# A change to a kernel

A Trainium2 kernel in raw Bass. Each change is traced through the code before it is run; then its result is given, and at the end why.

## The inputs

From the reference program:

~~~python
kernel_name = 'mk_xattn_seq_d4_seqx_r8_3a2d96'
~~~

The reference program's inputs, by name, type and shape:

~~~text
x: float32 [8, 100, 128]
ctx_1024: float32 [8, 1444, 128]
mask_Bx1xSxS2_bf0: bool [8, 1, 100, 1444]
L0_xattn_wq: float32 [128, 128]
L0_xattn_wk: float32 [128, 128]
L0_xattn_wv: float32 [128, 128]
L0_xattn_wo: float32 [128, 128]
L0_xattn_bo: float32 [128]
L0_xattn_gq: float32 [128]
L0_xattn_gkv: float32 [128]
L1_xattn_Wq: float32 [128, 128]
L1_xattn_bq: float32 [128]
L1_xattn_Wk: float32 [128, 128]
L1_xattn_bk: float32 [128]
L1_xattn_Wv: float32 [128, 128]
L1_xattn_bv: float32 [128]
L1_xattn_Wo: float32 [128, 128]
L1_xattn_bo: float32 [128]
L1_xattn_gamma: float32 [128]
L1_xattn_beta: float32 [128]
L2_xattn_Wq: float32 [128, 128]
L2_xattn_bq: float32 [128]
L2_xattn_Wk: float32 [128, 128]
L2_xattn_bk: float32 [128]
L2_xattn_Wv: float32 [128, 128]
L2_xattn_bv: float32 [128]
L2_xattn_W1: float32 [512, 128]
L2_xattn_b1: float32 [512]
L2_xattn_W2: float32 [128, 512]
L2_xattn_b2: float32 [128]
L2_xattn_ln_g: float32 [128]
L2_xattn_ln_b: float32 [128]
L3_xattn_Wq: float32 [128, 128]
L3_xattn_bq: float32 [128]
L3_xattn_Wk: float32 [128, 128]
L3_xattn_bk: float32 [128]
L3_xattn_Wv: float32 [128, 128]
L3_xattn_bv: float32 [128]
L3_xattn_ln_gamma: float32 [128]
L3_xattn_ln_beta: float32 [128]
~~~

## The kernel

This version passes the check below. Parts that the changes do not touch are left out, as marked.

~~~python
from contextlib import ExitStack
import numpy as np
import concourse.bass as bass
from concourse import mybir
F32 = mybir.dt.float32
F16 = mybir.dt.float16
BF16 = mybir.dt.bfloat16
U8 = mybir.dt.uint8
I32 = mybir.dt.int32
ALU = mybir.AluOpType
ACT = mybir.ActivationFunctionType
AX = mybir.AxisListType.X
B, S, D = 8, 100, 128
KEYS = 1444
H, DH = 16, 8
T, HT = 4, 4
QW = HT * S
FF = 512
NCH = 12
LONG = KEYS - (KEYS // NCH) * NCH
ROWS = [KEYS // NCH + (c < LONG) for c in range(NCH)]
COL = [sum(ROWS[:c]) for c in range(NCH + 1)]
SPANS = [(0, 4, ROWS[0]), (4, NCH, ROWS[4])]
GROUPS = [range(0, 4), range(4, 8), range(8, 12)]
SCALE = float(DH) ** -0.5
MASKED = [-30000.0, -1e30]
VW = 2 * (DH + 1)
PAIRS = H // 2
PR, SR, RING = 10, 3, 4
PARTS = 96
TWO_ONES = float(np.ones(2, np.float16).view(np.float32)[0])
ROW = {n: i for i, n in enumerate(
    ["gq", "bo0", "bv1", "bo1", "g1", "b1", "bv2", "g2", "b2", "ff2", "bv3", "g3", "b3"])}
COLC = {n: i for i, n in enumerate(["gkv", "bk1", "bk2", "bk3", "bq2", "ffb0", "ffb1", "ffb2", "ffb3"])}
NG = [3, 3, 0, 3]
STEPS = [T * NCH, T * NCH, 0, T * NCH]
EPS = [1e-6, 1e-5, 1e-5, 1e-6]
NSTEP = NCH * T
AT = {"ct0": 0, "ct1": 3, "ct2": 6, "O": 7, "k0": 9, "k1": 12, "OT": 13, "k2": 15, "wo": 16, "xT": 17, "q": 19,
      "v0": 22, "v1": 24, "v2": 26, "mk0": 28, "mk1": 30, "mk2": 32, "scale": 30, "mt0": 36, "mt1": 37, "mn": 41}
AT2 = {"cx": 4, "kqv": 7, "s0": 17, "s1": 19, "s2": 21, "s3": 23, "e0": 27, "e1": 28, "e2": 29, "e3": 30,
       "pt0": 31, "pt1": 33, "pt2": 34, "pt3": 35, "a": 42, "o": 44, "out": 45}
AT2_FF = {"out": 0, "scale": 13, "at": 18, "h": 23, "w2": 29}
HOLD = {"smax": 1.6, "k": 3.0, "v": 2.0, "ct": 2.0, "O": 2.8, "q": 2.6, "xT": 1.6, "mt": 2.6, "mn": 1.6, "OT": 1.8,
        "wo": 1.8, "mk": 2.0, "cx": 1.8, "kqv": 3.0, "s": 1.8, "pt": 1.8, "a": 1.8, "o": 3.0, "at": 1.8, "h": 6.0, "w": 1.8,
        "flag": 2.0}
TOGETHER = 4
VALUES_AT = [j // TOGETHER * TOGETHER + TOGETHER + SR - 1 for j in range(NSTEP)]
LEAD = 13
ACC_AT = 3
class Unit:
    def __init__(self, layer, batch):
        self.L, self.batch = layer, batch
        self.par = batch % 2
        self.third = (B * (layer if layer < 2 else 2) + batch) % 3
    def rows_of(self, tile):
        return tile[:, self.batch, :]
def build(nc, ctx_in, ctxT_in, x_in, mask_in, w_qkv, w_o, w_1, w_2, rows_in, cols_in, bq_in, which_in, headmask_in, heads_in,
          ident_in, causal_in, out):
    with ExitStack() as es:
        def sb(name, shape, dt=F32):
            return es.enter_context(nc.sbuf_tensor(name, shape, dt))
        def psum(name, banks=1):
            return es.enter_context(nc.psum_tensor(name, [128, 512 * banks], F32))
        wq = sb("wq", [128, 4, T, PARTS])
        wk = sb("wk", [128, 4, D])
        wv = sb("wv", [128, 4, D])
        wk16 = sb("wk16", [128, 2, 4, D], F16)
        wv16 = sb("wv16", [128, 2, 4, D], F16)
        wo = sb("wo", [128, 2, D])
        w1 = sb("w1", [128, FF])
        w2 = sb("w2", [128, FF // 128, D])
        rows = sb("rows", [S, len(ROW), D])
        cols = sb("cols", [128, len(COLC)])
        bq = sb("bq", [32 + T, 4, PARTS])
        bq16 = sb("bq16", [32 + T, 4, PARTS], F16)
        which = sb("which", [32 + T, QW + 1])
        which16 = sb("which16", [32 + T, QW], F16)
        headmask = sb("headmask", [PARTS, HT + 1])
        headmask16 = sb("headmask16", [PARTS, HT], F16)
        ident = sb("ident", [128, 128])
        ident16 = sb("ident16", [128, 128], F16)
        identb = sb("identb", [128, 128], BF16)
        masked_by = sb("masked_by", [128, 2, 128], BF16)
        causal = sb("causal", [S, S])
        heads = sb("heads", [128, H])
        bq2 = sb("bq2", [128, 1])
        half = sb("half", [128, NCH])
        ones = sb("ones", [128, 1])
        anymask = sb("anymask", [128, B * S * KEYS // 128], U8)
        maskcount = sb("maskcount", [128, 1])
        maskflag = sb("maskflag", [1, 1], I32)
        xall = sb("xall", [S, B, D])
        ssqx = sb("ssqx", [S, B])
        rinvx = sb("rinvx", [S, B])
        mask8 = sb("mask8", [S, KEYS], U8)
        maskb = sb("maskb", [S, KEYS], BF16)
        maskmax = sb("maskmax", [128, 2, NCH, S], BF16)
        maskexp = sb("maskexp", [128, 2, NCH, S], BF16)
        nat = sb("nat", [128, NCH, D])
        sq = sb("sq", [128, NCH, D])
        ssq = sb("ssq", [128, NCH])
        rinv = sb("rinv", [128, NCH])
        ctf = sb("ctf", [128, KEYS])
        ct = sb("ct", [128, 2, 2, KEYS], F16)
        kp = sb("kp", [128, 2, KEYS], F16)
        krep = sb("krep", [PARTS + 1, 2, T, KEYS], F16)
        vx = sb("vx", [128, 2, NCH * PAIRS, VW])
        xT = sb("xT", [128, S])
        qh = sb("qh", [PARTS, T, S], F16)
        qs = sb("qs", [PARTS, T, S], F16)
        qx = sb("qx", [PARTS + 1, 3, T, HT, S], F16)
        mx = sb("mx", [128, 2, T * QW], F16)
        mneg = sb("mneg", [S, H], F16)
        mrow = sb("mrow", [H, S], F16)
        probs = sb("probs", [128, PR, QW])
        osb = sb("osb", [128, QW])
        osum = sb("osum", [S, 2, H])
        oatt = sb("oatt", [S, 2, D])
        oT = sb("oT", [128, S])
        y = sb("y", [S, 2, D])
        squared = sb("squared", [S, 2, D])
        mv = sb("mv", [S, 2, 2])
        vare = sb("vare", [S, 2])
        rstd = sb("rstd", [S, 2])
        xn = sb("xn", [S, 2, D])
        cx2 = sb("cx2", [128, 2, S])
        k2 = sb("k2", [128, 2, S])
        v2 = sb("v2", [S, H, DH + 1])
        kq16 = sb("kq16", [128, 2, 2, S], F16)
        kbd2 = sb("kbd2", [128, 2, H, S], F16)
        heads16 = sb("heads16", [128, H], F16)
        osb2 = sb("osb2", [128, QW])
        sc2 = sb("sc2", [S, H, S])
        max2 = sb("max2", [S, H])
        pT2 = sb("pT2", [S, H, S])
        att2 = sb("att2", [S, D])
        aT2 = sb("aT2", [128, S])
        hT = sb("hT", [128, FF // 128, S])
        outsb = sb("outsb", [S, D])
        kept = nc.dram_tensor("kept", (2, 128, 2, KEYS), F16, kind="Internal").ap()
        sexp = [psum(f"sexp{i}") for i in range(SR)]
        acc = psum("acc")
        ring = [psum(f"ring{i}") for i in range(RING)]
        G = NG
        one, no2 = [1, 1, 0, 1], [1, 1, 0, 0]
        PER = {
            "ctx_loaded": [32, 16, 0, 16], "row_power": [1, 0, 0, 0], "ctx_normal": [1, 0, 0, 0],
            "ct_filled": [3, 0, 0, 0], "ct_read": [3, 0, 0, 0], "ct_high": G, "ct_low": G, "k_filled": G, "k_high": G, "k_lo": G,
            "xT_filled": one, "xT_ready": one, "q_filled": one, "q_high": one,
            "q_parts": one, "q_spread": one, "v_filled": G, "v_ready": G,
            "mask_loaded": [0, 16, 0, 0], "mask_copied": [0, 3, 0, 0], "mk_filled": [0, 3, 0, 0],
            "mask_ready": [0, 3, 0, 0], "maskexp_in": [0, 32, 0, 0],
            "smax_ready": STEPS, "smax_used": STEPS, "mt_filled": [2, 2, 0, 2],
            "m_ready": [2, 2, 0, 2], "mn_filled": one, "mrow_ready": one, "mrow_in": [16, 16, 0, 16],
            "sexp_ready": STEPS, "probs_ready": STEPS, "pv_done": STEPS,
            "acc_copied": one, "o_filled": one, "o_read": one, "o_normal": [0, 1, 0, 0], "oT_filled": no2,
            "oT_ready": no2, "wo_filled": no2, "wo_read": no2,
            "var_ready": [0, 1, 0, 1], "rstd_ready": [0, 1, 0, 1], "x_next": no2, "out_ready": [0, 0, 0, 1],
            "out_sent": [0, 0, 0, 16],
            "own_power": [1, 0, 0, 0], "squares_ready": [1, 0, 0, 0], "own_o": [1, 1, 0, 3], "own_y": [0, 1, 0, 0],
            "own_ln": [0, 4, 0, 4], "own_rinv": [1, 0, 0, 0],
        }
        for g in range(3):
            PER[f"krep_in{g}"] = [16 * 3 * bool(n) for n in NG]
            PER[f"k_kept{g}"] = [16 * bool(n) for n in NG]
        for name, per in {"cx2_in": 16, "cx2_filled": 1, "cx2_read": 1, "kqv2_filled": 1, "kqv2_read": 1,
                          "kq2_high": 1, "kq2_low": 1, "kbd2_ready": 1, "s2_filled": 4, "s2_read": 4, "max2_ready": 4, "less2_ready": 4,
                          "exp2_ready": 4, "pt2_filled": 4, "pt2_read": 4, "a2_filled": 1, "a2_read": 1, "o2_filled": 1, "o2_read": 1,
                          "var2_ready": 1, "rstd2_ready": 1, "att2_ready": 1, "at2_filled": 1, "at2_read": 1,
                          "h2_filled": 1, "h2_read": 4, "w2_filled": 1, "w2_read": 1, "x2_next": 1, "own_2": 7}.items():
            PER[name] = [0, 0, per, 0]
        setup_names = ["const_in", "pool_ready", "ones_ready", "acc_zero", "wk_ready", "x_ready", "rest_ready", "x_power", "x_root", "setup",
                       "mask_in_all", "mask_counted", "flag_filled", "flag_ready"]
        sem = {name: es.enter_context(nc.semaphore(name)) for name in list(PER) + setup_names}
        READ = {"xT": ("xT_ready", 1), "q": ("q_parts", 1), "mn": ("mrow_ready", 1), "O": ("o_read", 1),
                "mt0": ("m_ready", 1), "mt1": ("m_ready", 2), "OT": ("oT_ready", 1), "wo": ("wo_read", 1), "cx2": ("cx2_read", 1), "kqv2": ("kqv2_read", 1),
                "a2": ("a2_read", 1), "o2": ("o2_read", 1), "at2": ("at2_read", 1), "h2": ("h2_read", 4), "w2": ("w2_read", 1)}
        for t in range(T):
            READ[f"s2{t}"] = ("s2_read", t + 1)
            READ[f"pt2{t}"] = ("pt2_read", t + 1)
        for g in range(3):
            READ[f"ct{g}"] = ("ct_read", g + 1)
            READ[f"k{g}"] = ("k_lo", g + 1)
            READ[f"v{g}"] = ("v_ready", g + 1)
            READ[f"mk{g}"] = ("mask_ready", g + 1)
        def at(name, u, k):
            return sem[name], max(B * sum(PER[name][:u.L]) + PER[name][u.L] * u.batch + k, 0)
        def groups():
            return [(list(g), COL[g[0]], COL[g[-1] + 1] - COL[g[0]], ROWS[g[0]]) for g in GROUPS]
        def chunk(c):
            return COL[c], ROWS[c]
        def tile_of(j):
            return divmod(j, T)
        def max_tile(s, j):
            u, i = (s.top, j + LEAD) if j + LEAD < NSTEP else (s.prep, j + LEAD - NSTEP)
            return (u, i) if u is not None else None
        def other_products(s, n, j):
            prep, top, post = s.prep, s.top, s.post
            uses = []
            for g in range(3):
                if prep is not None and prep.L == 0 and j == AT[f"ct{g}"]:
                    uses.append((f"ct{g}", prep))
                if prep is not None and j == AT[f"k{g}"]:
                    uses.append((f"k{g}", prep))
                if prep is not None and prep.L == 1 and j == AT[f"mk{g}"]:
                    uses.append((f"mk{g}", prep))
                if top is not None and j == AT[f"v{g}"]:
                    uses.append((f"v{g}", top))
            for use, u in (("O", post), ("OT", post), ("wo", post), ("xT", prep), ("q", prep), ("mt0", top), ("mt1", top),
                           ("mn", top)):
                if u is not None and j == AT[use] and not (use in ("OT", "wo") and u.L == 3):
                    uses.append((use, u))
            if s.att2 is not None:
                for use, name in (("cx2", "cx"), ("kqv2", "kqv"), ("s20", "s0"), ("pt20", "pt0"), ("s21", "s1"), ("pt21", "pt1"),
                                  ("s22", "s2"), ("pt22", "pt2"), ("s23", "s3"), ("pt23", "pt3")):
                    if j == AT2[name]:
                        uses.append((use, s.att2))
                if j == AT2["a"]:
                    uses.append(("a2", s.att2))
                if j == AT2["o"]:
                    uses.append(("o2", s.att2))
            if s.ff2 is not None:
                for use, name in (("at2", "at"), ("h2", "h"), ("w2", "w2")):
                    if j == AT2_FF[name]:
                        uses.append((use, s.ff2))
            if n == FLAG_STAGE and j == NSTEP - 1:
                uses.append(("flag", None))
            return uses
        class Stage:
            def __init__(self, ahead=None, load=None, prep=None, top=None, exp=None, post=None):
                self.load, self.prep, self.top, self.exp, self.post = load, prep, top, exp, post
                self.att2, self.ff2 = [Unit(2, u.batch) if u is not None and u.L == 3 else None
                                       for u in (ahead, load)]
        def stage_of(n, units):
            def unit(i):
                return units[i] if 0 <= i < len(units) else None
            return Stage(unit(n + 4) if n >= 0 else None, unit(n + 3), unit(n + 2), unit(n + 1), unit(n), unit(n - 1))
        def pipeline(units, run, first=-3, last=None):
            n = first
            last = len(units) if last is None else last
            while n <= last:
                run(stage_of(n, units), n)
                n += 1
        SLOT = {}
        def key(use, u):
            return (use, u.L, u.batch) if u is not None else use
        free_at = [0.0] * RING
        def place(s, n):
            for j in range(NSTEP):
                m = max_tile(s, j)
                uses = [(f"smax{m[1]}", m[0])] if m is not None else []
                for i, (use, u) in enumerate(uses + other_products(s, n, j)):
                    slot = min(range(RING), key=lambda k: free_at[k])
                    SLOT[key(use, u)] = slot
                    now = max(NSTEP * n + j + 0.25 * i, free_at[slot])
                    free_at[slot] = now + HOLD[use.rstrip("0123456789")]
        def bank(use, u):
            return ring[SLOT[key(use, u)]]
        held = [None] * RING
        def await_read(pe, i):
            if held[i] is None:
                return
            use, u = held[i]
            if use == "flag":
                pe.wait_ge(sem["flag_ready"], 1)
            elif use[:4] == "smax":
                pe.wait_ge(*at("smax_used", u, int(use[4:]) + 1))
            else:
                pe.wait_ge(*at(READ[use][0], u, READ[use][1]))
        UNITS = [Unit(layer, b) for layer in (0, 1, 3) for b in range(B)]
        FLAG_STAGE = 0
        MASK_STAGES = B - 2, 2 * B - 1
# ... lines 274 to 277 left out
            def batch_of(array, u):
                size = int(np.prod(array.shape[1:]))
                flat = array.rearrange(" ".join("abcd"[:len(array.shape)]) + " -> (" + " ".join(
                    "abcd"[:len(array.shape)]) + ")")
                return flat[u.batch * size:u.batch * size + size]
            def load(u):
                src = batch_of(ctx_in, u)
                sp.wait_ge(*at("ct_filled", u, 0))
                full = KEYS // NCH
                sp.dma_start(nat[0:full, :, :], src[0:full * NCH * D].rearrange("(p c d) -> p c d", c=NCH, d=D)
                             ).then_inc(sem["ctx_loaded"], 16)
                sp.dma_start(nat[full:full + 1, 0:LONG, :], src[full * NCH * D:KEYS * D].rearrange("(b c d) -> b c d", b=1, d=D)
                             ).then_inc(sem["ctx_loaded"], 16)
            def load_transposed(u, before):
                sp.wait_ge(*at("ct_low", before, 3))
                sp.dma_start(ctf[:, :], ctxT_in[u.batch]).then_inc(sem["ctx_loaded"], 16)
            def load2(u):
                sp.wait_ge(*at("kqv2_filled", u, 0))
                sp.dma_start(cx2[:, 0, :], ctxT_in[u.batch, :, 0:S]).then_inc(sem["cx2_in"], 16)
            def keep_keys(u, g):
                _, c0, n, _ = groups()[g]
                sp.wait_ge(*at("k_lo", u, g + 1))
                sp.wait_ge(*at(f"krep_in{g}", u, PER[f"krep_in{g}"][u.L] * -1))
                sp.dma_start(kept[u.par, :, :, c0:c0 + n], kp[:, :, c0:c0 + n]).then_inc(sem[f"k_kept{g}"], 16)
            def replicate(u, g, before, steps):
                _, c0, n, _ = groups()[g]
                sp.wait_ge(*at(f"k_kept{g}", u, 16))
                if before is not None:
                    sp.wait_ge(*at("sexp_ready", before, steps))
                for j, part in enumerate((0, 0, 1)):
                    sp.dma_start(krep[32 * j:32 * j + 32, u.par, :, c0:c0 + n],
                                 kept[u.par, :, part, c0:c0 + n].rearrange("(t r) n -> r t n", t=T)
                                 ).then_inc(sem[f"krep_in{g}"], 16)
            def mask_copies(u, before):
                sp.wait_ge(*at("sexp_ready", before, 1))
                sp.wait_ge(*at("mask_ready", u, 3))
                full = KEYS // NCH
                sp.dma_start(maskexp[0:full, u.par, :, :], maskmax[0:full, u.par, :, :]
                             ).then_inc(sem["maskexp_in"], 16)
                sp.dma_start(maskexp[full:full + 1, u.par, 0:LONG, :], maskmax[full:full + 1, u.par, 0:LONG, :]
                             ).then_inc(sem["maskexp_in"], 16)
            def maximum_row(u):
                sp.wait_ge(*at("mrow_ready", u, 1))
                sp.dma_start(qx[PARTS:PARTS + 1, u.third, :, :, :].rearrange("o t f s -> o (t f) s"), mrow[:, :]
                             ).then_inc(sem["mrow_in"], 16)
            def store(u):
                dst = batch_of(out, u)
                count = at("out_ready", u, 1)
                sp.wait_ge(*count)
                sp.dma_start(dst.rearrange("(s d) -> s d", d=D), outsb[:, :]
                             ).then_inc(sem["out_sent"], 16)
# ... lines 329 to 366 left out
            def run(s, n):
                stage(s, n)
                if n == -3:
                    load_constants()
                    sp.dma_start(anymask[:, :], mask_in.rearrange("b o s k -> (b o s k)").rearrange(
                        "(p n) -> p n", p=128)).then_inc(sem["mask_in_all"], 16)
# ... lines 373 to 376 left out
            def context(u, g, before):
                _, c0, n, _ = groups()[g]
                pool.wait_ge(*(at("ct_read", u, g + 1) if u.L == 0 else at("ctx_loaded", u, 16)))
                if g == 0 and before is not None:
                    pool.wait_ge(*at("v_filled", before, 3))
                pool.tensor_copy(ct[:, u.par, 0, c0:c0 + n], ctf[:, c0:c0 + n]).then_inc(sem["ct_high"], 1)
                pool.wait_ge(*at("ct_high", u, g + 1))
                pool.tensor_tensor(ct[:, u.par, 1, c0:c0 + n], ctf[:, c0:c0 + n], ct[:, u.par, 0, c0:c0 + n], ALU.subtract
                                   ).then_inc(sem["ct_low"], 1)
            def root(u):
                k, names = (1, ("var2_ready", "rstd2_ready")) if u.L == 2 else (0, ("var_ready", "rstd_ready"))
                pool.wait_ge(*at(names[0], u, 1))
                pool.tensor_tensor(rstd[:, k:k + 1], vare[:, k:k + 1], half[0:S, 0:1], ALU.pow).then_inc(sem[names[1]], 1)
# ... lines 390 to 399 left out
            def less_maximum(u, t):
                h = slice(HT * t, HT * t + HT)
                pool.wait_ge(*at("max2_ready", u, t + 1))
                pool.tensor_tensor(sc2[:, h, :], sc2[:, h, :], max2[:, h].unsqueeze(2).broadcast_to([S, HT, S]), ALU.add
                                   ).then_inc(sem["less2_ready"], 1)
            def spread(u, before):
                if before is not None:
                    pool.wait_ge(*at("sexp_ready", before, NSTEP))
                pool.wait_ge(*at("q_parts", u, 1))
                for t in range(T):
                    last = pool.tensor_tensor(qx[0:PARTS, u.third, t, :, :],
                                              qs[:, t, :].unsqueeze(1).broadcast_to([PARTS, HT, S]),
                                              headmask16[:, :].unsqueeze(2).broadcast_to([PARTS, HT, S]), ALU.mult)
                last.then_inc(sem["q_spread"], 1)
            def squares(u):
                pool.wait_ge(*at("ctx_loaded", u, 32))
                for c0, c1, r in SPANS:
                    last = pool.tensor_tensor(sq[0:r, c0:c1, :], nat[0:r, c0:c1, :], nat[0:r, c0:c1, :], ALU.mult)
                last.then_inc(sem["squares_ready"], 1)
# ... lines 419 to 461 left out
        def grouped(run, out, w, x, **flags):
            for g in range(0, out.shape[0], 32):
                m = min(32, out.shape[0] - g)
                last = run(out[g:g + m], w[:, g:g + m], x, **flags)
            return last
        @block.tensor
        def _(pe):
            def begin(use, u):
                slot = SLOT[key(use, u)]
                await_read(pe, slot)
                held[slot] = (use, u)
                return ring[slot]
            def context(u, g):
                if g == 0:
                    pe.wait_ge(*at("ctx_normal", u, 1))
                ps = begin(f"ct{g}", u)
                chunks, c0, _, r = groups()[g]
                for c in chunks:
                    to = chunk(c)[0] - c0
                    last = pe.transpose(ps[:, to:to + r], nat[0:r, c, :], ident[0:r, 0:r])
                last.then_inc(sem["ct_filled"], 1)
# ... lines 483 to 515 left out
            def inputs(u):
                if u is UNITS[0]:
                    pe.wait_ge(sem["x_ready"], 1)
                if u.L == 1:
                    pe.wait_ge(*at("x_next", Unit(0, u.batch), 1))
                if u.L == 3:
                    pe.wait_ge(*at("x2_next", Unit(2, u.batch), 1))
                ps = begin("xT", u)
                grouped(pe.matmul, ps[:, 0:S], u.rows_of(xall), ident[0:S, 0:S], start=True, stop=True).then_inc(sem["xT_filled"], 1)
# ... lines 525 to 536 left out
            def add_mask(ps, tile, which, c, r):
                return grouped(pe.matmul, ps.rearrange("p (h s) -> p h s", h=HT), masked_by[0:r, which, 0:r],
                               tile[0:r, c, :].unsqueeze(1).broadcast_to([r, HT, S]), start=False, stop=True,
                               skip_group_check=True)
            def columns(c):
                return ROWS[c] if c % 4 == 3 else 128
# ... lines 543 to 558 left out
                last.then_inc(sem["smax_ready"], 1)
            def maxima(u, i):
                n = chunk(0)[1]
                pe.wait_ge(*at("smax_used", u, NSTEP))
                ps = begin(f"mt{i}", u)
                for t in range(T):
# ... lines 565 to 569 left out
            def maximum_rows(u):
                pe.wait_ge(*at("m_ready", u, 2))
                ps = begin("mn", u)
                pe.transpose(ps[0:H, :].bitcast(F16)[:, 0:S], mneg[:, :], ident16[0:S, 0:S]
                             ).then_inc(sem["mn_filled"], 1)
            def exp_product(u, j, masks):
                c, t = tile_of(j)
                c0, r = chunk(c)
                if j == 0:
# ... lines 579 to 581 left out
                    if u.L == 1:
                        pe.wait_ge(*at("maskexp_in", u, 32))
                pe.wait_ge(*at("probs_ready", u, j - SR + 1))
                ps = sexp[j % SR]
                n = columns(c)
                last = grouped(pe.matmul, ps[0:n, 0:QW], krep[:, u.par, t, c0:c0 + n],
# ... lines 588 to 592 left out
            def values(u, j):
                c, t = tile_of(j)
                r = chunk(c)[1]
                if j == 0:
# ... lines 597 to 599 left out
                    pe.wait_ge(*at("acc_copied", u, 0))
                if VALUES_AT[j] >= NSTEP and j % TOGETHER == 0:
                    pe.wait_ge(*at("probs_ready", u, j + TOGETHER))
                for p in range(2):
                    q, side = 2 * (t % 2) + p, t // 2
                    last = pe.matmul(acc[32 * q:32 * q + VW, 2 * S * side:2 * S * side + 2 * S],
                                     vx[0:r, u.par, PAIRS * c + 2 * t + p, :],
                                     probs[0:r, j % PR, 2 * S * p:2 * S * p + 2 * S],
                                     start=(c == 0 and side == 0), stop=(c == NCH - 1), skip_group_check=True)
                last.then_inc(sem["pv_done"], 1)
            def output(u):
                pe.wait_ge(*at("acc_copied", u, 1))
                ps = begin("O", u)
                for t in range(T):
                    last = pe.transpose(ps[0:S, 128 * t:128 * t + 128], osb[:, S * t:S * t + S], ident[:, :])
                last.then_inc(sem["o_filled"], 1)
            def output_back(u):
                pe.wait_ge(*at("o_normal" if u.L else "o_read", u, 1))
                ps = begin("OT", u)
                grouped(pe.matmul, ps[:, 0:S], oatt[:, 0, :], ident[0:S, 0:S], start=True, stop=True).then_inc(sem["oT_filled"], 1)
            def project(u):
                pe.wait_ge(*at("oT_ready", u, 1))
                ps = begin("wo", u)
                grouped(pe.matmul, ps[0:S, 0:D], oT[:, :], wo[:, u.L, :], start=True, stop=True).then_inc(sem["wo_filled"], 1)
            def context_input2(u):
                pe.wait_ge(*at("x_next", Unit(1, u.batch), 1))
                ps = begin("cx2", u)
                grouped(pe.matmul, ps[:, 0:S], u.rows_of(xall), ident[0:S, 0:S], start=True, stop=True).then_inc(sem["cx2_filled"], 1)
            def keys_queries_values2(u):
                pe.wait_ge(*at("cx2_read", u, 1))
                pe.wait_ge(*at("cx2_in", u, 16))
                ps = begin("kqv2", u)
                grouped(pe.matmul, ps[:, 0:S], wk[:, 2, :], cx2[:, 0, :], start=True, stop=True)
                for t in range(T):
                    pe.matmul(ps[32 * t:32 * t + 32, S:2 * S], wq[:, 2, t, 0:32], cx2[:, 1, :], start=True, stop=True)
                grouped(pe.matmul, ps[0:S, 2 * S:2 * S + D], cx2[:, 0, :], wv[:, 2, :], start=True, stop=True
                        ).then_inc(sem["kqv2_filled"], 1)
# ... lines 637 to 645 left out
            def transposed2(u, t):
                pe.wait_ge(*at("exp2_ready", u, t + 1))
                ps = begin(f"pt2{t}", u)
                for h in range(HT):
                    last = pe.transpose(ps[0:S, S * h:S * h + S], sc2[:, HT * t + h, :], ident[0:S, 0:S])
                last.then_inc(sem["pt2_filled"], 1)
# ... lines 652 to 662 left out
            def output2(u):
                pe.wait_ge(*at("a2_read", u, 1))
                ps = begin("o2", u)
                for t in range(T):
                    last = pe.transpose(ps[0:S, 128 * t:128 * t + 128], osb2[:, S * t:S * t + S], ident[:, :])
                last.then_inc(sem["o2_filled"], 1)
            def attention_back2(u):
                pe.wait_ge(*at("att2_ready", u, 1))
                ps = begin("at2", u)
                grouped(pe.matmul, ps[:, 0:S], att2[:, :], ident[0:S, 0:S], start=True, stop=True).then_inc(sem["at2_filled"], 1)
            def hidden2(u):
                pe.wait_ge(*at("at2_read", u, 1))
                ps = begin("h2", u)
                for j in range(FF // 128):
                    last = grouped(pe.matmul, ps[:, S * j:S * j + S], w1[:, 128 * j:128 * j + 128], aT2[:, :], start=True,
                                   stop=True)
                last.then_inc(sem["h2_filled"], 1)
            def feed_forward2(u):
                pe.wait_ge(*at("h2_read", u, FF // 128))
                ps = begin("w2", u)
                for j in range(FF // 128):
                    last = grouped(pe.matmul, ps[0:S, 0:D], hT[:, j, :], w2[:, j, :], start=(j == 0), stop=(j == FF // 128 - 1),
                                   skip_group_check=True)
                last.then_inc(sem["w2_filled"], 1)
# ... lines 687 to 708 left out
            def flag_sum():
                pe.wait_ge(sem["mask_counted"], 1)
                ps = begin("flag", None)
                pe.matmul(ps[0:1, 0:1], maskcount[:, :], ones[:, :], start=True, stop=True
                          ).then_inc(sem["flag_filled"], 1)
# ... lines 714 to 752 left out
                        flag_sum()
            pe.wait_ge(sem["const_in"], 16 * 15)
            pipeline(UNITS, stage, last=MASK_STAGES[0] - 1)
            flag = pe.value_load(maskflag[0:1, 0:1])
            before = list(held)
            with pe.If(flag != 0):
                pipeline(UNITS, lambda s, n: stage(s, n, masks=True), *MASK_STAGES)
            held[:] = before
            with pe.Else():
                pipeline(UNITS, stage, *MASK_STAGES)
            pipeline(UNITS, stage, first=MASK_STAGES[1] + 1)
            held[:] = [None] * RING
        @block.scalar
        def _(act):
            def context(u, g, before):
                _, c0, n, _ = groups()[g]
                act.wait_ge(*at("ct_filled", u, g + 1))
                if g == 0 and before is not None:
                    act.wait_ge(*at("ct_low", before, 3))
                act.mul(ctf[:, c0:c0 + n], bank(f"ct{g}", u)[:, 0:n], cols[:, COLC["gkv"]:COLC["gkv"] + 1]
                        ).then_inc(sem["ct_read"], 1)
            def keys(u, g):
                _, c0, n, _ = groups()[g]
                if g == 0:
                    for i in range(3):
                        act.wait_ge(*at(f"k_kept{i}", u, 0))
                act.wait_ge(*at("k_filled", u, g + 1))
                dst, src = kp[:, 0, c0:c0 + n], bank(f"k{g}", u)[:, 0:n]
                bk = COLC[f"bk{u.L}"] if u.L else 0
                op = act.activation(dst, src, ACT.Identity, bias=cols[:, bk:bk + 1]) if u.L else act.copy(dst, src)
                op.then_inc(sem["k_high"], 1)
            def vals(u, g):
                chunks, _, _, r = groups()[g]
                if u is UNITS[0]:
                    act.wait_ge(sem["pool_ready"], 6)
                act.wait_ge(*at("v_filled", u, g + 1))
                a0, a1 = PAIRS * chunks[0], PAIRS * (chunks[-1] + 1)
                act.copy(vx[0:r, u.par, a0:a1, :].rearrange("p a (f e) -> p a f e", f=2)[:, :, :, 0:DH],
                         bank(f"v{g}", u)[0:r, 0:2 * DH * (a1 - a0)].rearrange("p (a f d) -> p a f d", f=2, d=DH)
                         ).then_inc(sem["v_ready"], 1)
            def mask_bytes(u, g):
                _, c0, n, _ = groups()[g]
                if g == 0:
                    act.wait_ge(*at("mask_loaded", u, 16))
                act.copy(maskb[:, c0:c0 + n], mask8[:, c0:c0 + n]).then_inc(sem["mask_copied"], 1)
            def mask(u, g):
                c0, r = GROUPS[g][0], ROWS[GROUPS[g][0]]
                act.wait_ge(*at("mk_filled", u, g + 1))
                act.copy(maskmax[0:r, u.par, c0:c0 + 4, :], bank(f"mk{g}", u)[0:r, :].bitcast(BF16)[:, 0:4 * S].rearrange(
                    "p (c s) -> p c s", c=4)).then_inc(sem["mask_ready"], 1)
            def inputs(u):
                act.wait_ge(*at("xT_filled", u, 1))
                act.copy(xT[:, :], bank("xT", u)[:, 0:S]).then_inc(sem["xT_ready"], 1)
            def queries(u):
                act.wait_ge(*at("q_filled", u, 1))
                act.wait_ge(*at("q_parts", u, 0))
                act.copy(qh[:, :, :], bank("q", u)[0:PARTS, 0:T * S].rearrange("p (t s) -> p t s", t=T)).then_inc(sem["q_high"], 1)
            def maximum_rows(u):
                act.wait_ge(*at("mn_filled", u, 1))
                act.wait_ge(*at("mrow_in", u, 0))
                act.copy(mrow[:, :], bank("mn", u)[0:H, :].bitcast(F16)[:, 0:S]).then_inc(sem["mrow_ready"], 1)
            def exps(u, j):
                r = chunk(j // T)[1]
                act.wait_ge(*at("pv_done", u, j - PR + 1))
                act.wait_ge(*at("sexp_ready", u, j + 1))
                act.activation(probs[0:r, j % PR, :], sexp[j % SR][0:r, 0:QW], ACT.Exp).then_inc(sem["probs_ready"], 1)
            def accumulated(u):
                act.wait_ge(*at("pv_done", u, STEPS[u.L]))
                act.copy(osb[:, :], acc[:, 0:QW]).then_inc(sem["acc_copied"], 1)
            def output_back(u):
                act.wait_ge(*at("oT_filled", u, 1))
                act.copy(oT[:, :], bank("OT", u)[:, 0:S]).then_inc(sem["oT_ready"], 1)
            def layer2(s, j):
                u = s.att2
                if u is not None:
                    if j == AT2["cx"]:
                        act.wait_ge(*at("cx2_filled", u, 1))
                        act.copy(cx2[:, 1, :], bank("cx2", u)[:, 0:S]).then_inc(sem["cx2_read"], 1)
                    if j == AT2["kqv"]:
                        act.wait_ge(*at("kqv2_filled", u, 1))
                        act.activation(k2[:, 0, :], bank("kqv2", u)[:, 0:S], ACT.Identity, bias=cols[:, COLC["bk2"]:COLC["bk2"] + 1])
                        act.activation(k2[:, 1, :], bank("kqv2", u)[:, S:2 * S], ACT.Identity, bias=bq2[:, :])
                        act.copy(v2[:, :, 0:DH], bank("kqv2", u)[0:S, 2 * S:2 * S + D].rearrange("s (h d) -> s h d", d=DH)
                                 ).then_inc(sem["kqv2_read"], 1)
                    for t in range(T):
                        if t == 0 and j == AT2["a"] + 1:
                            act.wait_ge(*at("a2_filled", u, 1))
                            act.copy(osb2[:, :], bank("a2", u)[:, 0:QW]).then_inc(sem["a2_read"], 1)
                        if j == AT2[f"e{t}"]:
                            h = slice(HT * t, HT * t + HT)
                            act.wait_ge(*at("less2_ready", u, t + 1))
                            act.activation(sc2[:, h, :], sc2[:, h, :], ACT.Exp).then_inc(sem["exp2_ready"], 1)
                        if j == AT2[f"pt{t}"]:
                            act.wait_ge(*at("pt2_filled", u, t + 1))
                            act.copy(pT2[:, HT * t:HT * t + HT, :].rearrange("p h s -> p (h s)"), bank(f"pt2{t}", u)[0:S, 0:QW]
                                     ).then_inc(sem["pt2_read"], 1)
                u = s.ff2
                if u is not None:
                    if j == AT2_FF["at"]:
                        act.wait_ge(*at("at2_filled", u, 1))
                        act.copy(aT2[:, :], bank("at2", u)[:, 0:S]).then_inc(sem["at2_read"], 1)
                    if j == AT2_FF["h"]:
                        act.wait_ge(*at("h2_filled", u, 1))
                        for i in range(FF // 128):
                            k = COLC["ffb0"] + i
                            act.activation(hT[:, i, :], bank("h2", u)[:, S * i:S * i + S], ACT.Gelu, bias=cols[:, k:k + 1]
                                           ).then_inc(sem["h2_read"], 1)
            def stage(s, n):
                for j in range(NSTEP):
                    if s.exp is not None:
                        exps(s.exp, j)
                    if s.post is not None and j == ACC_AT:
                        accumulated(s.post)
                    for g in range(3):
                        if s.prep is not None and s.prep.L == 0 and j == AT[f"ct{g}"]:
                            context(s.prep, g, s.top)
                        if s.prep is not None and j == AT[f"k{g}"]:
                            keys(s.prep, g)
                        if s.prep is not None and s.prep.L == 1 and j == AT[f"mk{g}"]:
                            mask(s.prep, g)
                        if s.top is not None and j == AT[f"v{g}"]:
                            vals(s.top, g)
                    if s.post is not None and s.post.L < 3 and j == AT["OT"]:
                        output_back(s.post)
                    if s.prep is not None and j == AT["xT"]:
                        inputs(s.prep)
                    if s.prep is not None and j == AT["q"]:
                        queries(s.prep)
                    for g in range(3):
                        if s.prep is not None and s.prep.L == 1 and j == AT[f"mk{g}"] - 4:
                            mask_bytes(s.prep, g)
                    layer2(s, j)
                    if n == FLAG_STAGE - 1 and j == AT["v2"] + 1:
                        act.wait_ge(sem["mask_in_all"], 16)
                        act.activation(anymask[:, :], anymask[:, :], ACT.Copy, accum_out=maskcount[:, :]
                                       ).then_inc(sem["mask_counted"], 1)
                    if s.top is not None and j == AT["mn"]:
                        maximum_rows(s.top)
                    if n == FLAG_STAGE and j == NSTEP - 1:
                        act.wait_ge(sem["flag_filled"], 1)
                        act.copy(maskflag[:, :], bank("flag", None)[0:1, 0:1]).then_inc(sem["flag_ready"], 1)
            act.wait_ge(sem["const_in"], 16 * 15)
            pipeline(UNITS, stage)
        @block.vector
        def _(dve):
            counted = {}
            def own(name, u, op):
                k = (name, u.L, u.batch)
                counted[k] = counted.get(k, 0) + 1
                assert counted[k] <= PER[name][u.L]
                op.then_inc(sem[name], 1)
            def settled(name, u):
                dve.wait_ge(*at(name, u, counted[name, u.L, u.batch]))
            def power(u, part):
                if part == 0:
                    dve.wait_ge(*at("squares_ready", u, 1))
                c0, c1, r = SPANS[part]
                op = dve.tensor_reduce(ssq[0:r, c0:c1], sq[0:r, c0:c1, :], AX, ALU.add)
                if part == 1:
                    own("own_power", u, op)
                    settled("own_power", u)
                    for c0, c1, r in SPANS:
                        op = dve.tensor_scalar(ssq[0:r, c0:c1], ssq[0:r, c0:c1], 1.0 / D, EPS[0], ALU.mult, ALU.add)
                    op.then_inc(sem["row_power"], 1)
            def keys(u, g):
                _, c0, n, _ = groups()[g]
                dve.wait_ge(*at("k_high", u, g + 1))
                bk = COLC[f"bk{u.L}"] if u.L else 0
                dst, src, high = kp[:, 1, c0:c0 + n], bank(f"k{g}", u)[:, 0:n], kp[:, 0, c0:c0 + n]
                if u.L:
                    op = dve.scalar_tensor_tensor(out=dst, in0=src, scalar=cols[:, bk:bk + 1], in1=high, op0=ALU.add,
                                                  op1=ALU.subtract)
                else:
                    op = dve.tensor_tensor(dst, src, high, ALU.subtract)
                op.then_inc(sem["k_lo"], 1)
            def queries(u):
                dve.wait_ge(*at("q_high", u, 1))
                dve.wait_ge(*at("q_spread", u, 0))
                dve.scalar_tensor_tensor(out=qs[:, :, :], in0=qh[:, :, :], scalar=headmask[:, HT:HT + 1],
                                         in1=bank("q", u)[0:PARTS, 0:T * S].rearrange("p (t s) -> p t s", t=T),
                                         op0=ALU.mult, op1=ALU.add).then_inc(sem["q_parts"], 1)
            def maximum(u, i):
                c, t = divmod(i, T)
                r = chunk(c)[1]
                dve.wait_ge(*at("smax_ready", u, i + 1))
                src, dst = bank(f"smax{i}", u)[0:r, 0:QW], mx[0:r, u.par, QW * t:QW * t + QW]
                if c == 0:
                    op = dve.tensor_copy(dst, src)
                else:
                    op = dve.tensor_tensor(dst, src, dst, ALU.max)
                op.then_inc(sem["smax_used"], 1)
            def maxima(u, i):
                dve.wait_ge(*at("mt_filled", u, i + 1))
                dve.tensor_reduce(mneg[:, 8 * i:8 * i + 8], bank(f"mt{i}", u)[0:S, :].bitcast(F16).rearrange(
                    "s (h n) -> s h n", h=8)[:, :, 0:chunk(0)[1]], AX, ALU.max, negate=True).then_inc(sem["m_ready"], 1)
            def centre(u, src, ready, part):
                k, own_name, done = (1, "own_2", "var2_ready") if u.L == 2 else (0, "own_ln", "var_ready")
                settled(ready if part == 0 else own_name, u)
                if part == 0:
                    own(own_name, u, dve.tensor_reduce(mv[:, k, 0:1], src, AX, ALU.add))
                if part == 1:
                    own(own_name, u, dve.scalar_tensor_tensor(out=xn[:, k, :], in0=mv[:, k, 0:1].broadcast_to([S, D]),
                                                              scalar=-1.0 / D, in1=src, op0=ALU.mult, op1=ALU.add))
                if part == 2:
                    own(own_name, u, dve.tensor_tensor_reduce(squared[:, k, :], xn[:, k, :], xn[:, k, :], 1.0, 0.0, ALU.mult,
                                                              ALU.add, mv[:, k, 1:2]))
                if part == 3:
                    dve.tensor_scalar(vare[:, k:k + 1], mv[:, k, 1:2], 1.0 / D, EPS[u.L], ALU.mult, ALU.add
                                      ).then_inc(sem[done], 1)
            def scale(u, dst, done, part):
                k, own_name, ready = (1, "own_2", "rstd2_ready") if u.L == 2 else (0, "own_ln", "rstd_ready")
                if part == 0:
                    dve.wait_ge(*at(ready, u, 1))
                    own(own_name, u, dve.scalar_tensor_tensor(out=xn[:, k, :], in0=xn[:, k, :], scalar=rstd[:, k:k + 1],
                                                              in1=rows[:, ROW[f"g{u.L}"], :], op0=ALU.mult, op1=ALU.mult))
                if part == 1:
                    settled(own_name, u)
                    dve.tensor_tensor(dst, xn[:, k, :], rows[:, ROW[f"b{u.L}"], :], ALU.add).then_inc(sem[done], 1)
            def residual(u):
                return u.rows_of(xall)
            def output(u, part):
                o = bank("O", u)[0:S, :].rearrange("s (a f q v) -> s f a q v", a=2, f=2, q=4)
                sums = osum[:, 0, :].rearrange("s (a q f) -> s f a q", a=2, q=4)
                to = oatt[:, 0, :].rearrange("s (a q f d) -> s f a q d", a=2, q=4, f=2)
                if part == 0:
                    dve.wait_ge(*at("o_filled", u, 1))
                    for f in range(2):
                        op = dve.reciprocal(sums[:, f], o[:, f, :, :, (DH + 1) * f + DH])
                    own("own_o", u, op)
                if part == 1:
                    settled("own_o", u)
                    for f in range(2):
                        op = dve.tensor_tensor(to[:, f], o[:, f, :, :, (DH + 1) * f:(DH + 1) * f + DH],
                                               sums[:, f].unsqueeze(3).broadcast_to([S, 2, 4, DH]), ALU.mult)
                    op.then_inc(sem["o_read"], 1)
                if part == 2 and u.L == 1:
                    dve.wait_ge(*at("o_read", u, 1))
                    dve.tensor_tensor(oatt[:, 0, :], oatt[:, 0, :], rows[:, ROW["bv1"], :], ALU.add).then_inc(sem["o_normal"], 1)
                if part == 2 and u.L == 3:
                    dve.wait_ge(*at("o_read", u, 1))
                    own("own_o", u, dve.tensor_tensor(y[:, 0, :], oatt[:, 0, :], rows[:, ROW["bv3"], :], ALU.add))
                if part == 3 and u.L == 3:
                    settled("own_o", u)
                    own("own_o", u, dve.tensor_tensor(y[:, 0, :], y[:, 0, :], residual(u), ALU.add))
            def projected(u, part):
                if part == 0:
                    dve.wait_ge(*at("wo_filled", u, 1))
                    dve.tensor_tensor(y[:, 0, :], bank("wo", u)[0:S, 0:D], rows[:, ROW[f"bo{u.L}"], :], ALU.add
                                      ).then_inc(sem["wo_read"], 1)
                if part == 1 and u.L == 0:
                    dve.wait_ge(*at("wo_read", u, 1))
                    dve.tensor_tensor(residual(u), y[:, 0, :], residual(u), ALU.add).then_inc(sem["x_next"], 1)
                if part == 1 and u.L == 1:
                    dve.wait_ge(*at("wo_read", u, 1))
                    own("own_y", u, dve.tensor_tensor(y[:, 0, :], y[:, 0, :], residual(u), ALU.add))
            def causal2(u, t):
                dve.wait_ge(*at("s2_filled", u, t + 1))
                dve.tensor_tensor(sc2[:, HT * t:HT * t + HT, :], bank(f"s2{t}", u)[0:S, 0:QW].rearrange("p (h s) -> p h s", h=HT),
                                  causal[:, :].unsqueeze(1).broadcast_to([S, HT, S]), ALU.add).then_inc(sem["s2_read"], 1)
            def maximum2(u, t):
                dve.wait_ge(*at("s2_read", u, t + 1))
                dve.tensor_reduce(max2[:, HT * t:HT * t + HT], sc2[:, HT * t:HT * t + HT, :], AX, ALU.max, negate=True
                                  ).then_inc(sem["max2_ready"], 1)
            def output2(u, part):
                o = bank("o2", u)[0:S, :].rearrange("s (a f q v) -> s f a q v", a=2, f=2, q=4)
                sums = osum[:, 1, :].rearrange("s (a q f) -> s f a q", a=2, q=4)
                to = oatt[:, 1, :].rearrange("s (a q f d) -> s f a q d", a=2, q=4, f=2)
                if part == 0:
                    dve.wait_ge(*at("o2_filled", u, 1))
                    for f in range(2):
                        op = dve.reciprocal(sums[:, f], o[:, f, :, :, (DH + 1) * f + DH])
                    own("own_2", u, op)
                if part == 1:
                    settled("own_2", u)
                    for f in range(2):
                        op = dve.tensor_tensor(to[:, f], o[:, f, :, :, (DH + 1) * f:(DH + 1) * f + DH],
                                               sums[:, f].unsqueeze(3).broadcast_to([S, 2, 4, DH]), ALU.mult)
                    op.then_inc(sem["o2_read"], 1)
                if part == 2:
                    dve.wait_ge(*at("o2_read", u, 1))
                    own("own_2", u, dve.tensor_tensor(y[:, 1, :], oatt[:, 1, :], rows[:, ROW["bv2"], :], ALU.add))
                if part == 3:
                    settled("own_2", u)
                    own("own_2", u, dve.tensor_tensor(y[:, 1, :], y[:, 1, :], residual(u), ALU.add))
            def feed_forward2(u, part):
                if part == 0:
                    dve.wait_ge(*at("w2_filled", u, 1))
                    dve.tensor_tensor(y[:, 1, :], bank("w2", u)[0:S, 0:D], rows[:, ROW["ff2"], :], ALU.add
                                      ).then_inc(sem["w2_read"], 1)
                if part == 1:
                    dve.wait_ge(*at("w2_read", u, 1))
                    dve.tensor_tensor(residual(u), y[:, 1, :], att2[:, :], ALU.add).then_inc(sem["x2_next"], 1)
            def layer2(s, j):
                u = s.att2
                if u is not None:
                    for t in range(T):
                        if j == AT2[f"s{t}"]:
                            causal2(u, t)
                        if j == AT2[f"s{t}"] + 1:
                            maximum2(u, t)
                    for part in range(2):
                        if j == AT2["out"] + part:
                            output2(u, part)
                u = s.ff2
                if u is not None:
                    for part in range(4):
                        if part > 1 and j == AT2_FF["out"] + part:
                            output2(u, part)
                        if j == AT2_FF["out"] + 4 + part:
                            centre(u, y[:, 1, :], "own_2", part)
                    for part in range(2):
                        if j == AT2_FF["scale"] + part:
                            scale(u, att2[:, :], "att2_ready", part)
                        if j == AT2_FF["w2"] + 1 + part:
                            feed_forward2(u, part)
            def stage(s, n):
                for j in range(NSTEP):
                    m = max_tile(s, j)
                    if m is not None:
                        maximum(*m)
                    u = s.post
                    if u is not None:
                        for part in range(4):
                            if j == AT["O"] + 1 + part:
                                output(u, part)
                            if u.L == 3 and j == AT["O"] + 5 + part:
                                centre(u, y[:, 0, :], "own_o", part)
                            if u.L == 1 and j == AT["wo"] + 3 + part:
                                centre(u, y[:, 0, :], "own_y", part)
                        for part in range(2):
                            if u.L < 3 and j == AT["wo"] + 1 + part:
                                projected(u, part)
                            if u.L == 1 and j == AT["scale"] + part:
                                scale(u, residual(u), "x_next", part)
                            if u.L == 3 and j == AT["scale"] + part:
                                if part == 1:
                                    dve.wait_ge(*at("out_sent", u, 0))
                                scale(u, outsb[:, :], "out_ready", part)
                    for g in range(3):
                        if s.prep is not None and j == AT[f"k{g}"] + 1:
                            keys(s.prep, g)
                    if s.prep is not None and j == AT["q"]:
                        queries(s.prep)
                    for part in range(2):
                        if s.load is not None and s.load.L == 0 and j == AT["v2"] + 3 + 3 * part:
                            power(s.load, part)
                    for i in range(2):
                        if s.top is not None and j == AT[f"mt{i}"]:
                            maxima(s.top, i)
                    layer2(s, j)
            steps = [0]
            def step(op):
                steps[0] += 1
                op.then_inc(sem["setup"], 1)
                dve.wait_ge(sem["setup"], steps[0])
            dve.memset(krep[PARTS:PARTS + 1, :, :, :].rearrange("o a t k -> o (a t k)").bitcast(F32), TWO_ONES
                       ).then_inc(sem["ones_ready"], 1)
            dve.memset(acc[:, :], 0.0).then_inc(sem["acc_zero"], 1)
            pipeline(UNITS, stage, last=-3)
            dve.wait_ge(sem["const_in"], 16 * 15)
            def split(w, high, low):
                step(dve.tensor_copy(high, w))
                return dve.tensor_tensor(low, w, high, ALU.subtract)
            split(wk[:, :, :], wk16[:, 0], wk16[:, 1]).then_inc(sem["wk_ready"], 1)
            sqx = kbd2[0:S, :, :, :].rearrange("s a h k -> s (a h k)").bitcast(F32)[:, 0:B * D].rearrange("s (b d) -> s b d", d=D)
            step(dve.tensor_tensor(sqx, xall[:, :, :], xall[:, :, :], ALU.mult))
            step(dve.tensor_reduce(ssqx[:, :], sqx, AX, ALU.add))
            dve.tensor_scalar(ssqx[:, :], ssqx[:, :], 1.0 / D, EPS[0], ALU.mult, ALU.add).then_inc(sem["x_power"], 1)
            dve.tensor_scalar(wq[:, :, :, :], wq[:, :, :, :], SCALE, None, ALU.mult)
            dve.tensor_copy(headmask16[:, :], headmask[:, 0:HT])
            step(dve.tensor_scalar(bq[:, :, :], bq[:, :, :], SCALE, None, ALU.mult))
# ... lines 1124 to 1141 left out
def kernel(**inputs):
# ... lines 1143 to 1148 left out
    def copies(w):
        parts = w.reshape(w.shape[:-1] + (T, 1, 32))
        return np.concatenate([parts] * 3, axis=-2).reshape(w.shape[:-1] + (T, PARTS))
# ... lines 1152 to 1163 left out
    which = np.zeros((32 + T, QW + 1), np.float32)
# ... lines 1165 to 1183 left out
    for name, value in arrays.items():
        arrays[name] = np.ascontiguousarray(value)
        args.append(nc.dram_tensor(f"in_{name}", value.shape, U8 if name == "mask" else F32, kind="ExternalInput").ap())
    out = nc.dram_tensor("out_0", (B, S, D), F32, kind="ExternalOutput").ap()
# ... lines 1188 to 1191 left out
~~~

## The check

Each version is built for the chip and then run in the instruction-level simulator with its race detector on. The run must end, and the outputs must be finite and agree with the reference within bounds. A version can fail by a data race, a semaphore race, a deadlock, NaN or inf, wrong values, a read of memory that it has not written, or a refusal by the build. The simulator fills memory that was never written with NaN and refuses most reads of bytes that still belong to an earlier tile.

## Change 1, to the kernel above

~~~diff
--- before.py
+++ after.py
@@ -26,7 +26,7 @@
 MASKED = [-30000.0, -1e30]
 VW = 2 * (DH + 1)
 PAIRS = H // 2
-PR, SR, RING = 10, 3, 4
+PR, SR, RING = 10, 2, 5
 PARTS = 96
 TWO_ONES = float(np.ones(2, np.float16).view(np.float32)[0])
 ROW = {n: i for i, n in enumerate(
@@ -44,7 +44,7 @@
 HOLD = {"smax": 1.6, "k": 3.0, "v": 2.0, "ct": 2.0, "O": 2.8, "q": 2.6, "xT": 1.6, "mt": 2.6, "mn": 1.6, "OT": 1.8,
         "wo": 1.8, "mk": 2.0, "cx": 1.8, "kqv": 3.0, "s": 1.8, "pt": 1.8, "a": 1.8, "o": 3.0, "at": 1.8, "h": 6.0, "w": 1.8,
         "flag": 2.0}
-TOGETHER = 4
+TOGETHER = 2
 VALUES_AT = [j // TOGETHER * TOGETHER + TOGETHER + SR - 1 for j in range(NSTEP)]
 LEAD = 13
 ACC_AT = 3
~~~

### Trace

1. The diff, in order.
- `PR, SR, RING = 10, 2, 5`: score banks `sexp` go from 3 to 2, ring banks from 4 to 5; `exp_product`'s wait and `SLOT` follow.
- `TOGETHER = 2`: pairs instead of fours; `VALUES_AT` and the late `probs_ready` wait in `values` follow.

2. Banks. `sexp` 2, `acc` 1, `ring` 5: 8 of 8, as 3 + 1 + 4 was. Each is `[128, 512]` F32, one bank. SBUF is untouched, `probs` keeping PR = 10.

3. Are two score banks guarded? `pe.wait_ge(*at("probs_ready", u, j - SR + 1))` now asks j-1. At j=2 the count 1 means exp 0 has read bank 0. At j=25, 24 means exps 0..23 are done, and the former owner of bank 1 is 23. For the next unit's j=0, the wait is 47 of the previous 48, so 0..46 are done; bank 0 was last used by 46. Correct at the seam, since 48 is even.

4. Do the value products see finished probabilities? `VALUES_AT[j]` is now j//2*2+3: steps 3,3,5,5, ... At step 3, `exp_product(3)` asks for count 2, covering 0 and 1. At step 25, count 24 covers 22 and 23. At step 47, count 46 covers 44 and 45. Tiles 46 and 47 get 49, so `VALUES_AT[j] >= NSTEP and j % TOGETHER == 0` holds at 46 and asks for 48. The PE `stage` is left out, but the passing constants (step 4k+6, count 4k+4) need exactly this same-step wait; the previous step's would cover one tile too few. That places `exp_product` ahead of `values` in a step.

5. Can `probs` be overwritten early? `exps` waits `pv_done` at j-9. At j=20 the count 11 covers tile 10, owner of slot 0. At a unit seam 48 is not a multiple of 10: the next unit's j=0 uses slot 0, last held by tile 40, while the count covers only 0..38. Is that open? `exps` also waits `sexp_ready` j+1, and product 0 of the next unit follows values 40, 41 (step 43) on the PE. The Trainium skill says matmuls start and complete in program order, so this closes. Slots 6 and 7, last held by tiles 46 and 47, are read at next-stage step 1, before products 6 and 7.

6. Does `acc` survive the earlier start? `values(u, 0)` moves from step 6 to step 3, the very step of `ACC_AT = 3`. The scalar queue runs `exps(3)`, then `accumulated`, which waits for 48 `pv_done`. The old unit's final pair is due at position 49-48 = 1, formerly 2. On the PE, `exp_product(3)` goes out, then `values(0)` waits `acc_copied`. Is there a cycle? `exps(3)` needs only `exp_product(3)`, already issued by step 4's order; `exps(3)` also needs only an old `pv_done` of 42. The copy then runs and releases the PE. No cycle, and `values(u, 0)` cannot overwrite the old sums before the copy.

7. Does PE run-ahead of two instead of three starve a reader? With `exps(j)` done, the PE may go through `exp_product(j+2)`. Scalar reads at step j use fills from step j or earlier: `mn` 41/41, `h` 23/23, `a` 42 read at 43. The late values at 1 serve `accumulated` at 3. None needs a fill beyond j.

8. Ring slots. `begin` calls `await_read` on the slot's previous owner whichever slot `place` chose, and `READ` names the last reader: `k_lo`, `q_parts`, `o_read`. Could the new map reuse a bank before its reader's step, locking PE and VectorE? `O` at 7 is read until step 9; its hold 2.8 keeps it to at least 9.8. A fifth bank and unchanged `HOLD` values relieve the choice of the least `free_at`. The branch restores `held[:] = before`, independent of ring length.

9. Does the fifth bank expose unwritten memory? `osb2` copies 128 partitions of `a2`, and `values2` is left out, so its covered rows cannot be read off. Layer 2 begins only after many `ct` transposes and `smax` tiles have cycled through all banks, the latter through `columns(c)`, 128 for three chunks in four. The fp16 `mt`/`mn` writes leave finite patterns. The later read takes only v up to 17.

10. Weighing. The PE `stage`, part of `exp_product` and part of setup are unseen, so a hard-wired bank or step there would remain a risk. The riskiest new access is `values(u, 0)` writing `acc` at step 3; `pe.wait_ge(*at("acc_copied", u, 0))` closes it. All printed formulas scale with SR and TOGETHER, so a pass is forecast.

Verdict before the run: it passes the check (chance of passing: 85 in 100).

### Result

The version failed with a data race.

~~~text
RaceCondition: Single-core race (core 0)
READ(mx) without proper synchronization with prior op WRITE(mx) which is DVE instruction #39, but this READ is only synchronized with DVE instructions through #38.
Prior Instruction I-36083 : DVE TensorCopy wait:S[smax_ready]>=3 out=[dt.float16@mx_set+800:[[3200, 121], [1, 400]]] in=[dt.float32@ring1_set:[[512, 121], [1, 400]]]  update:S[smax_used]++1
Current Instruction I-36091 : DVE TensorTensor wait:S[smax_ready]>=7 out=[dt.float16@mx_set+800:[[3200, 121], [1, 400]]] in=[dt.float32@ring0_set:[[512, 121], [1, 400]], dt.float16@mx_set+800:[[3200, 121], [1, 400]]] op=AluOpType.max  update:S[smax_used]++1
~~~

## Trying a fix

The waits `smax_ready` 3 and 7 identify `maximum` at i=2 and i=6, both t=2. The first copies into the `mx` columns that the second reads; both are VectorE instructions, and program order alone does not complete the write. The second waits only `smax_ready`, so its cover came through `begin`, where PE awaits the bank's previous reader. With four banks cycling, product 6 reused tile 2's bank and thus awaited `smax_used` 3. Setting RING to 5 puts tile 2 in ring1 and tile 6 in ring0, the bank of tile 1: count 2 is covered, hence #38 and not #39. A repair can await tile i-T itself, count i-T+1. In `maximum` this holds for every bank count; a ring of four would undo the change. The other printed VectorE read-after-writes have their own waits.

~~~diff
--- before.py
+++ after.py
@@ -940,4 +940,5 @@
                     op = dve.tensor_copy(dst, src)
                 else:
+                    dve.wait_ge(*at("smax_used", u, i - T + 1))
                     op = dve.tensor_tensor(dst, src, dst, ALU.max)
                 op.then_inc(sem["smax_used"], 1)
~~~

Tile 6 now waits for count 3, which includes tile 2's write; every later chunk does the same for its predecessor at i-4. The awaited instruction is already issued on the same queue, so no cycle arises, and the uncounted increments follow the counted ones. No count or memory total changes. The remaining risk is another ordering borrowed from four ring banks or three score banks in a left-out line, hidden by this early stop. Chance of passing: 84 in 100.

The patched version passed the check.

The patch cures the reported race with a real edge to tile i-4, and keeps all of the change; the patched version was not run on a chip. "ring0, the bank of tile 1" is false: by `place`, tile 1 sat in ring4, reused by tile 5.

## Why change 1 failed

A wait that guards a bank orders only what that bank's reuse reaches. Among any five successive tiles, four banks must repeat one, so `await_read` also covered tile i-4; with five, only tile i-5 is certain. The PE lines that issue the `smax` products are left out, so that they open their banks with `begin` is inferred; the coverage through #38 fits it.

On a chip, not run, the Trainium skill's VectorE page says a same-engine read after write is unsafe without a semaphore, but also measured that one intervening VectorE op removes the stale read. Tiles 3, 4 and 5 intervene, so by that measurement only the checker objects.

The trace in hindsight. Step 8 took up the fifth bank but only asked whether a bank could be refilled before its reader: "`begin` calls `await_read` on the slot's previous owner". It assumed that this wait protects nothing but the bank. No step visited `maximum`, whose `dve.tensor_tensor(dst, src, dst, ALU.max)` reads `mx` back, and no step treated `mx` as shared between VectorE instructions.

Elsewhere the same queue often orders its own results explicitly with `settled` and `own`, so the missing wait in `maximum` stands out; the patched version adds it.

Step 10's "All printed formulas scale with SR and TOGETHER" left out `RING`, the constant at fault. The counts in steps 3 and 5 agree with the code.

To carry over. When a ring of banks grows, look for any buffer that an engine writes and later reads back, such as an accumulator updated in place, whose order rested on bank reuse: compare the ring's length with the distance between dependent tiles, and if the ring is longer, require another wait, direct or through another engine, that covers the earlier write, or an explicit drain between the two.
